# Reordering of the stage hand-overs, of the last pair before the output phase, and of the block reloads at the WO/W3 switch

A Trainium2 kernel in raw Bass for eight cores, reviewed for correctness before it was run.

## The reference

~~~python
import numpy as np
import jax
import jax.numpy as jnp
def _softmax(x, axis=-1):
    return jax.nn.softmax(x, axis=axis)
def _gelu(x):
    return jax.nn.gelu(x, approximate=True)
def _silu(x):
    return jax.nn.silu(x)
def _sigmoid(x):
    return jax.nn.sigmoid(x)
def _layernorm(x, axis=-1, eps=1e-5):
    m = jnp.mean(x, axis=axis, keepdims=True)
    v = jnp.var(x, axis=axis, keepdims=True)
    return (x - m) / jnp.sqrt(v + eps)
def _scatter_add(tgt, idx, src, axis=0):
    return tgt.at[idx].add(src)
def _segment_sum(src, seg, n):
    return jax.ops.segment_sum(src, seg, n)
kernel_name = 'mk_prb_d1_jaxref_2048_968005'
def setup_inputs(seed: int = 0):
    np.random.seed(seed)
    _w = jnp.asarray
    def _L0_attn_setup():
        import jax, jax.numpy as jnp
        import numpy as np
        HIDDEN = 2048
        INTER = 4096
        KCONV = 4096
        DT_RANK = 128
        SSM_N = 16
        B_SZ, SEQ = (2, 4096)
        key = jax.random.key(seed)
        ks = jax.random.split(key, 8)
        s = 0.02
        return {'hidden_states': jax.random.normal(ks[0], (B_SZ, SEQ, HIDDEN), jnp.float32), 'W_in': jax.random.normal(ks[1], (2 * INTER, HIDDEN), jnp.float32) * s, 'conv_w': jax.random.normal(ks[2], (INTER, KCONV), jnp.float32) * s, 'W_x': jax.random.normal(ks[3], (DT_RANK + 2 * SSM_N, INTER), jnp.float32) * s, 'W_dt': jax.random.normal(ks[4], (INTER, DT_RANK), jnp.float32) * s, 'b_dt': jax.random.normal(ks[5], (INTER,), jnp.float32) * s, 'D': jnp.ones((INTER,), jnp.float32), 'W_out': jax.random.normal(ks[6], (HIDDEN, INTER), jnp.float32) * s}
    _L0_attn_in = _L0_attn_setup()
    def _L0_ffn_setup():
        import jax, jax.numpy as jnp
        import numpy as np
        B, P = (32, 256)
        DIMS = [2048, 4096, 4096, 2048]
        key = jax.random.key(seed)
        ks = jax.random.split(key, 7)
        def lin(k, fan_out, fan_in):
            s = 1.0 / np.sqrt(fan_in)
            return jax.random.uniform(k, (fan_out, fan_in), jnp.float32, -s, s)
        return {'classifier_input': jax.random.normal(ks[0], (B, P, DIMS[0]), jnp.float32), 'W1': lin(ks[1], DIMS[1], DIMS[0]), 'b1': jax.random.uniform(ks[2], (DIMS[1],), jnp.float32, -0.02, 0.02), 'W2': lin(ks[3], DIMS[2], DIMS[1]), 'b2': jax.random.uniform(ks[4], (DIMS[2],), jnp.float32, -0.02, 0.02), 'W3': lin(ks[5], DIMS[3], DIMS[2]), 'b3': jax.random.uniform(ks[6], (DIMS[3],), jnp.float32, -0.02, 0.02)}
    _L0_ffn_in = _L0_ffn_setup()
    _d = {
        "L0_attn_hidden_states": _L0_attn_in["hidden_states"],
        "L0_attn_W_in": _L0_attn_in["W_in"],
        "L0_attn_conv_w": _L0_attn_in["conv_w"],
        "L0_attn_W_x": _L0_attn_in["W_x"],
        "L0_attn_W_dt": _L0_attn_in["W_dt"],
        "L0_attn_b_dt": _L0_attn_in["b_dt"],
        "L0_attn_D": _L0_attn_in["D"],
        "L0_attn_W_out": _L0_attn_in["W_out"],
        "L0_ffn_W1": _L0_ffn_in["W1"],
        "L0_ffn_b1": _L0_ffn_in["b1"],
        "L0_ffn_W2": _L0_ffn_in["W2"],
        "L0_ffn_b2": _L0_ffn_in["b2"],
        "L0_ffn_W3": _L0_ffn_in["W3"],
        "L0_ffn_b3": _L0_ffn_in["b3"],
    }
    _x0 = _d["L0_attn_hidden_states"]
    _d["L0_attn_hidden_states"] = jax.random.normal(jax.random.fold_in(jax.random.key(seed), 1), (1, 8192, 2048), dtype=_x0.dtype)
    del _x0
    return _d
def reference(L0_attn_hidden_states, L0_attn_W_in, L0_attn_conv_w, L0_attn_W_x, L0_attn_W_dt, L0_attn_b_dt, L0_attn_D, L0_attn_W_out, L0_ffn_W1, L0_ffn_b1, L0_ffn_W2, L0_ffn_b2, L0_ffn_W3, L0_ffn_b3):
    def _L0_attn_ref(hidden_states, W_in, conv_w, W_x, W_dt, b_dt, D, W_out):
        import jax, jax.numpy as jnp
        import numpy as np
        HIDDEN = 2048
        INTER = 4096
        KCONV = 4096
        DT_RANK = 128
        SSM_N = 16
        B_SZ, SEQ = (2, 4096)
        xz = jnp.einsum('bsh,ih->bsi', hidden_states, W_in)
        x, z = jnp.split(xz, 2, axis=-1)
        x = jnp.einsum('bsk,ik->bsi', x, conv_w)
        x_proj = jnp.einsum('bsi,pi->bsp', x, W_x)
        delta_raw = x_proj[..., :DT_RANK]
        B = x_proj[..., DT_RANK:DT_RANK + SSM_N]
        C = x_proj[..., DT_RANK + SSM_N:]
        delta = jax.nn.softplus(jnp.einsum('bsr,ir->bsi', delta_raw, W_dt))
        y = x * D
        z = jax.nn.silu(z)
        return jnp.einsum('bsi,hi->bsh', y * z, W_out)
    def _L0_ffn_ref(classifier_input, W1, b1, W2, b2, W3, b3):
        import jax, jax.numpy as jnp
        import numpy as np
        B, P = (32, 256)
        DIMS = [2048, 4096, 4096, 2048]
        x = classifier_input
        x = jax.nn.relu(jnp.einsum('bpd,hd->bph', x, W1) + b1)
        x = jax.nn.relu(jnp.einsum('bpd,hd->bph', x, W2) + b2)
        out = jnp.einsum('bpd,od->bpo', x, W3) + b3
        return out
    x = L0_attn_hidden_states
    xn = _layernorm(x, axis=-1)
    x = x + _L0_attn_ref(xn, L0_attn_W_in, L0_attn_conv_w, L0_attn_W_x, L0_attn_W_dt, L0_attn_b_dt, L0_attn_D, L0_attn_W_out) + _L0_ffn_ref(xn, L0_ffn_W1, L0_ffn_b1, L0_ffn_W2, L0_ffn_b2, L0_ffn_W3, L0_ffn_b3)
    return x
~~~

## The kernel before

This version passed the check below.

~~~python
import numpy as np
import ml_dtypes
from contextlib import ExitStack
import concourse.bass as bass
import concourse.mybir as mybir
from concourse.bass_utils import run_bass_kernel_spmd
F32 = mybir.dt.float32
F16 = mybir.dt.float16
BF16 = mybir.dt.bfloat16
AF = mybir.ActivationFunctionType
ALU = mybir.AluOpType
HID = 2048
INTER = 4096
SEQ = 8192
N_CORES = 8
TC = SEQ // N_CORES
NT = TC // 128
TH = 512
NPAIR = 16
NCH = 4
CW = 256
BLK = {"11": 0, "22": 1, "12": 2, "21": 3}
FM = [
    dict(w="WX", nk=8, kind="copy", dst="X1S", src=None),
    dict(w="WZ", nk=8, kind="silu", dst="ZS", src=None),
    dict(w="W1", nk=8, kind="relu", bcol=0, dst="H1S", src=None),
    dict(w="WC", nk=16, kind="gate", dst="GS", src="X1S"),
    dict(w="W2", nk=16, kind="relu", bcol=32, dst="H2S", src="H1S"),
]
TM = [
    dict(w="WO", src="GS", res="XB", dst="PS"),
    dict(w="W3", src="H2S", res="PS", dst="OUT"),
]
class Ctr:
    def __init__(self, name):
        self.name = name
        self.v = 0
        self.h = None
class Line:
    def __init__(self):
        self.ops = []
        self.met = {}
    def need(self, *toks):
        for t in toks:
            if t is None:
                continue
            c, v = t
            if self.met.get(c, 0) < v:
                self.met[c] = v
                self.ops.append(lambda e, c=c, v=v: e.wait_ge(c.h, v))
    def do(self, fn, c=None, n=1):
        if c is None:
            self.ops.append(fn)
            return None
        c.v += n
        self.ops.append(lambda e: fn(e).then_inc(c.h, n))
        return (c, c.v)
def build_program():
    nc = bass.Bass("TRN2", target_bir_lowering=False)
    dram = {}
    def din(name, shape, dt):
        dram[name] = nc.dram_tensor(name, shape, dt, kind="ExternalInput")
    din("X", [TC, HID], F32)
    for st in FM:
        din(st["w"], [128, NPAIR * 4 * st["nk"] * 128], F16)
    for st in TM:
        din(st["w"], [128, NCH * 4 * 16 * CW], F16)
    din("CONST", [128, 97], F32)
    din("IDH", [128, 128], BF16)
    din("BB3", [128, HID], F32)
    dram["OUT"] = nc.dram_tensor("OUT", [TC, HID], F32, kind="ExternalOutput")
    for name in ("X1S", "ZS", "H1S", "GS", "H2S"):
        dram[name] = nc.dram_tensor(name, [128, 4 * 16 * TH], BF16, kind="Internal")
    for name in ("XB", "PS"):
        dram[name] = nc.dram_tensor(name, [TC, HID], F32, kind="Internal")
    sp, pool, pe, dve, act = Line(), Line(), Line(), Line(), Line()
    ctrs = []
    def ctr(name):
        c = Ctr(name)
        ctrs.append(c)
        return c
    c_pe, c_act, c_dve, c_pool = ctr("pe"), ctr("act"), ctr("dve"), ctr("pool")
    c_wr = [ctr(f"wr{i}") for i in range(12)]
    c_wo = [ctr(f"wo{i}") for i in range(9)]
    c_xl = [ctr(f"xl{i}") for i in range(NT)]
    c_k = [ctr(f"k{i}") for i in range(2)]
    c_st = [ctr(f"st{i}") for i in range(3)]
    c_zl = [ctr(f"zl{i}") for i in range(3)]
    c_fl = [ctr(f"fl{i}") for i in range(7)]
    c_bx = [ctr(f"bx{i}") for i in range(2)]
    c_bs = [ctr(f"bs{i}") for i in range(2)]
    c_b3 = ctr("b3")
    c_rl = [ctr(f"rl{i}") for i in range(6)]
    c_rs = [ctr(f"rs{i}") for i in range(6)]
    with ExitStack() as ctx:
        def sb(name, cols, dt):
            return ctx.enter_context(nc.sbuf_tensor(name, [128, cols], dt))
        sF = sb("sF", 7 * 8192, BF16)
        sW = sb("sW", 9 * 4096, F16)
        sM = sb("sM", 5120, F32)
        sST = sb("sST", NT * 32, F32)
        sCN = sb("sCN", 97, F32)
        sID = sb("sID", 128, BF16)
        ps = [ctx.enter_context(nc.psum_tensor(f"ps{b}", [128, 512], F32)) for b in range(8)]
        for c in ctrs:
            c.h = ctx.enter_context(nc.semaphore(c.name))
        def f_at(slot, dt=BF16, lo=0, n=8192):
            ap = sF[:, slot * 8192 + lo:slot * 8192 + lo + n]
            return ap if dt == BF16 else ap.bitcast(dt)
        def f_f32(slot, half):
            return sF[:, slot * 8192 + half * 4096:slot * 8192 + (half + 1) * 4096].bitcast(F32)
        def e_buf(i):
            return sM[:, i * 512:(i + 1) * 512]
        def fbuf(i):
            return sM[:, 1024 + i * 512:1024 + (i + 1) * 512]
        def stg(i, q=None):
            ap = sM[:, 2048 + i * 1024:2048 + (i + 1) * 1024].bitcast(BF16)
            return ap if q is None else ap[:, q * 512:(q + 1) * 512]
        def ring(i):
            return sM[:, 2048 + i * 512:2048 + (i + 1) * 512]
        tk_cn = act.do(lambda e: e.dma_start(sCN[:], dram["CONST"][:]), c_k[0], 16)
        tk_id = act.do(lambda e: e.dma_start(sID[:], dram["IDH"][:]), c_k[1], 16)
        def xt(j):
            s = j % 6
            return f_f32(4 + s // 2, s % 2)
        def xtm(j):
            return sM[:, (j % 4) * 1024:(j % 4 + 1) * 1024].bitcast(BF16)
        tk_x = {}
        tk_norm = {}
        def load_x(j):
            if j >= 6:
                sp.need(tk_norm[j - 6])
            tk_x[j] = sp.do(lambda e: e.dma_start(xt(j), dram["X"][j * 128:(j + 1) * 128, :]),
                            c_xl[j], 16)
        pairs = [(si, p) for si in range(len(FM)) for p in range(NPAIR)]
        NG = len(pairs)
        gran = [None] * 18
        tk_wr = {}
        raw_at = {}
        def raw_base(g):
            nk = FM[pairs[g][0]]["nk"]
            return (g % 6) * 4096 if nk == 8 else ((g - 48) % 3) * 8192
        holder = [None] * 12
        next_w = [0]
        def load_ready(upto, ahead):
            while next_w[0] < min(NG, upto + 1 + ahead):
                g = next_w[0]
                n4 = 4 * FM[pairs[g][0]]["nk"] * 128
                places = range(raw_base(g) // 2048, (raw_base(g) + n4) // 2048)
                if any(holder[x] is not None and holder[x] > upto for x in places):
                    return
                load_w(g)
                for x in places:
                    holder[x] = g
                next_w[0] += 1
        def load_w(g):
            si, p = pairs[g]
            st = FM[si]
            nk = st["nk"]
            n = nk * 128
            base = raw_base(g)
            raw_at[g] = base
            g0, gn = base // 2048, 4 * n // 2048
            ci = 2 * (base // 4096)
            toks = []
            for a in range(2):
                sp.need(*[gran[x] for x in range(g0 + a * gn // 2, g0 + (a + 1) * gn // 2)])
                c0 = (p * 4 + 2 * a) * n
                toks.append(sp.do(
                    lambda e, a=a, c0=c0, base=base, n=n, w=st["w"]:
                    e.dma_start(sW[:, base + 2 * a * n:base + (2 * a + 2) * n],
                                dram[w][:, c0:c0 + 2 * n]),
                    c_wr[ci + a], 16))
            tk_wr[g] = toks
        def w_at(g, m):
            n = FM[pairs[g][0]]["nk"] * 128
            if m in (3, 7, 6, 4):
                c0 = raw_at[g] + {3: 0, 7: 1, 6: 2, 4: 3}[m] * n
            else:
                c0 = 24576 + (g % 2) * 6144 + {5: 0, 2: 1, 1: 2}[m] * 2048
            return c0, n
        tk_w = {}
        def w_op(line, c, out, a, b, sub):
            return line.do(lambda e: e.tensor_tensor(out, a, b, ALU.subtract if sub else ALU.add), c)
        def w_sum(g, m):
            c0, n = w_at(g, m)
            raw = [sW[:, raw_at[g] + i * n:raw_at[g] + (i + 1) * n] for i in range(4)]
            out = sW[:, c0:c0 + n]
            a, b, sub = {5: (0, 1, False), 2: (2, 3, False), 1: (0, 3, False),
                         6: (2, 0, True), 7: (1, 3, True)}[m]
            dve.need(tk_wr[g][0] if m == 5 else None, tk_wr[g][1] if m != 5 else None)
            if m in (5, 2, 1):
                dve.need(gran[c0 // 2048])
            else:
                dve.need(tk_w[(g, {6: 2, 7: 5}[m])], tk_w[(g, 1)])
            tk_w[(g, m)] = w_op(dve, c_dve, out, raw[a], raw[b], sub)
        form = {}
        form_tok = {}
        rawblk = {}
        def f_sum(si, m, out, a, b, sub, dt, nchunk, n, toks):
            got = []
            w = n // nchunk
            for i in range(nchunk):
                dve.need(*toks)
                o, x, y = (v[:, i * w:(i + 1) * w] for v in (out, a, b))
                got.append(w_op(dve, c_dve, o, x, y, sub))
            form[(si, m)] = out
            form_tok[(si, m)] = got
        tk_pe = {}
        def product(key, si, m, bank, g, extra):
            st = FM[si]
            nk = st["nk"]
            c0, _ = w_at(g, m)
            rhs = form[(si, m)]
            ftok = form_tok[(si, m)]
            per = nk // len(ftok)
            if m in (3, 4):
                pe.need(tk_wr[g][0 if m == 3 else 1])
            else:
                pe.need(tk_w[(g, m)])
            pe.need(*extra)
            first = m in (5, 2, 1)
            for k in range(nk):
                if k % per == 0:
                    pe.need(ftok[k // per])
                last = k == nk - 1
                def mm(e, k=k, st0=(first and k == 0), last=last):
                    return e.matmul(ps[bank][:], sW[:, c0 + k * 128:c0 + (k + 1) * 128],
                                    rhs[:, k * TH:(k + 1) * TH], start=st0, stop=last,
                                    skip_group_check=True)
                tk = pe.do(mm, c_pe if last else None)
            tk_pe[key] = tk
        for j in range(6):
            load_x(j)
        load_ready(-1, 1)
        tk_rstd, tk_evac, bank_tok = {}, {}, {}
        EVB = [0, 1, 2, 3]
        ev_n = [0]
        def stats_dve(j):
            sbase = j * 32
            dve.need(tk_x[j])
            for q in range(4):
                t = dve.do(lambda e, q=q: e.bn_stats(sST[:, sbase + q * 6:sbase + q * 6 + 6],
                                                     xt(j)[:, q * 512:(q + 1) * 512]), c_dve)
            dve.need(t)
            return dve.do(lambda e: e.bn_aggr(sST[:, sbase + 24:sbase + 26],
                                              sST[:, sbase:sbase + 24]), c_dve)
        def rstd_act(j, tok):
            sbase = j * 32
            act.need(tok, tk_cn)
            t = act.do(lambda e: e.activation(sST[:, sbase + 26:sbase + 27], sST[:, sbase + 25:sbase + 26],
                                              AF.Ln, bias=sCN[:, 96:97], scale=1.0), c_act)
            act.need(t)
            tk_rstd[j] = act.do(lambda e: e.activation(sST[:, sbase + 27:sbase + 28],
                                                       sST[:, sbase + 26:sbase + 27],
                                                       AF.Exp, bias=0.0, scale=-0.5), c_act)
        def norm_dve(j):
            sbase = j * 32
            dve.need(tk_rstd[j])
            if j >= 4:
                dve.need(tk_tr[j - 4])
            tk_norm[j] = dve.do(lambda e: e.tensor_scalar(
                xtm(j), xt(j), sST[:, sbase + 24:sbase + 25], sST[:, sbase + 27:sbase + 28],
                ALU.subtract, ALU.mult), c_dve)
        tk_tr = {}
        tr_tok = {}
        def transposes(j):
            pe.need(tk_norm[j], tk_id)
            for q in range(2):
                b = EVB[ev_n[0] % 4]
                pe.need(bank_tok.get(b))
                view = ps[b][:].bitcast(BF16)
                for kk in range(8):
                    k = q * 8 + kk
                    tok = pe.do(lambda e, k=k, kk=kk, view=view: e.transpose(
                        view[:, kk * 128:(kk + 1) * 128],
                        xtm(j)[:, k * 128:(k + 1) * 128], sID[:]), c_pe if kk == 7 else None)
                tr_tok[(j, q)] = (b, tok)
                ev_n[0] += 1
                evac_tr(j, q)
            tk_tr[j] = tok
        XN = {"22": (0, 0), "11": (0, 4096), "12": (2, 0), "21": (2, 4096)}
        def evac_tr(j, q):
            b, tok = tr_tok[(j, q)]
            blk = f"{q + 1}{j // 4 + 1}"
            s, lo = XN[blk]
            dst = f_at(s, F16, lo, 4096).rearrange("p (k t) -> p k t", k=8)[:, :, (j % 4) * 128:(j % 4 + 1) * 128]
            src = ps[b][:].bitcast(BF16).rearrange("p (k t) -> p k t", k=8)
            if q == 1 and j % 2 == 1:
                dve.need(tok)
                t = dve.do(lambda e: e.tensor_copy(dst, src), c_dve)
            else:
                act.need(tok)
                t = act.do(lambda e: e.activation(dst, src, AF.Copy, bias=0.0, scale=1.0), c_act)
            bank_tok[b] = t
            tk_evac.setdefault(blk, []).append(t)
        agg = {}
        agg[0] = stats_dve(0)
        rstd_act(0, agg[0])
        agg[1] = stats_dve(1)
        norm_dve(0)
        rstd_act(1, agg[1])
        transposes(0)
        for j in range(2, NT):
            agg[j] = stats_dve(j)
            norm_dve(j - 1)
            rstd_act(j, agg[j])
            transposes(j - 1)
            if j - 2 + 6 < NT:
                load_x(j - 2 + 6)
        norm_dve(NT - 1)
        transposes(NT - 1)
        load_ready(-1, 5)
        xn = {b: f_at(s, F16, lo, 4096) for b, (s, lo) in XN.items()}
        w_sum(0, 5)
        w_sum(0, 2)
        w_sum(0, 1)
        ev = tk_evac
        for si in range(3):
            form[(si, 5)], form_tok[(si, 5)] = xn["22"], [ev["22"][-1]]
            form[(si, 2)], form_tok[(si, 2)] = xn["11"], [ev["11"][-1]]
        x_in = {b: ev[b] for b in ev}
        def all_of(*bs):
            return [t for b in bs for t in x_in[b]]
        f_sum(0, 1, f_at(3, F16, 0, 4096), xn["11"], xn["22"], False, F16, 2, 4096, all_of("11", "22"))
        f_sum(0, 3, f_at(1, F16, 0, 4096), xn["12"], xn["22"], True, F16, 2, 4096, all_of("12", "22"))
        f_sum(0, 4, f_at(1, F16, 4096, 4096), xn["21"], xn["11"], True, F16, 2, 4096, all_of("21", "11"))
        f_sum(0, 6, xn["12"], xn["12"], xn["11"], False, F16, 2, 4096, [form_tok[(0, 3)][-1]])
        f_sum(0, 7, xn["21"], xn["21"], xn["22"], False, F16, 2, 4096, [form_tok[(0, 4)][-1]])
        for si in (1, 2):
            for m in (1, 3, 4, 6, 7):
                form[(si, m)], form_tok[(si, m)] = form[(0, m)], form_tok[(0, m)]
        for b in ("22", "11"):
            pe.need(*x_in[b])
        pe.need(*[bank_tok[b] for b in EVB])
        tk_bs = {}
        tk_ba = {}
        def xb_load(j):
            i = j % 2
            if j == 0:
                pool.need(*[tk_norm[x] for x in range(NT)])
                t = pool.do(lambda e: e.dma_start(f_f32(5, 0), dram["BB3"][:]), c_b3, 16)
                tk_bs["b3"] = t
            if j >= 2:
                pool.need(tk_bs[j - 2])
            tk_bs[("l", j)] = pool.do(lambda e: e.dma_start(f_f32(4, i), dram["X"][j * 128:(j + 1) * 128, :]),
                                      c_bx[i], 16)
        def xb_add(j):
            i = j % 2
            pool.need(tk_bs["b3"], tk_bs[("l", j)])
            t = pool.do(lambda e: e.tensor_tensor(f_f32(4, i), f_f32(4, i), f_f32(5, 0), ALU.add), c_pool)
            pool.need(t)
            tk_bs[j] = pool.do(lambda e: e.dma_start(dram["XB"][j * 128:(j + 1) * 128, :], f_f32(4, i)),
                               c_bs[i], 16)
        tk_s2, tk_d, tk_e, tk_c22, tk_c11 = {}, {}, {}, {}, {}
        tk_o = {}
        tk_store = {}
        tk_z = {}
        stored = {}
        bank_a, bank_b, bank_c = {}, {}, {}
        def banks(g):
            s = g % 2
            return 3 * s, 3 * s + 1, 3 * s + 2
        def snap_b(g):
            _, b, _ = banks(g)
            act.need(tk_pe[(g, 2)], tk_c11.get(g - 2), tk_o.get((g - 2, "11")), tk_c22.get(g - 2))
            tk_s2[g] = act.do(lambda e: e.activation(e_buf(g % 2), ps[b][:], AF.Copy, bias=0.0, scale=1.0), c_act)
        def make_d(g):
            a, _, _ = banks(g)
            dve.need(tk_s2[g], tk_pe[(g, 5)])
            tk_d[g] = dve.do(lambda e: e.tensor_tensor(e_buf(g % 2), ps[a][:], e_buf(g % 2), ALU.add), c_dve)
        def make_e(g):
            _, _, c = banks(g)
            dve.need(tk_d[g], tk_pe[(g, 1)])
            tk_e[g] = dve.do(lambda e: e.tensor_tensor(e_buf(g % 2), ps[c][:], e_buf(g % 2), ALU.subtract), c_dve)
        def bias_of(st, p, half):
            col = st["bcol"] + half * 16 + p
            return sCN[:, col:col + 1]
        def d_of(p, half):
            return sCN[:, 64 + half * 16 + p:65 + half * 16 + p]
        def free_stage(line, g):
            line.need(tk_store.get(g - 3))
        def emit_final(g, blk, src, tok):
            si, p = pairs[g]
            st = FM[si]
            half = int(blk[0]) - 1
            dst = stg(g % 3, BLK[blk])
            kind = st["kind"]
            if kind == "gate":
                dve.need(tok, tk_z[g])
                tk_o[(g, blk)] = dve.do(lambda e: e.scalar_tensor_tensor(
                    dst, src, d_of(p, half), dst, ALU.mult, ALU.mult), c_dve)
                return
            act.need(tok)
            free_stage(act, g)
            if kind == "copy":
                fn = lambda e: e.activation(dst, src, AF.Copy, bias=0.0, scale=1.0)
            elif kind == "silu":
                fn = lambda e: e.activation(dst, src, AF.Silu, bias=0.0, scale=1.0)
            else:
                fn = lambda e: e.activation(dst, src, AF.Relu, bias=bias_of(st, p, half), scale=1.0)
            tk_o[(g, blk)] = act.do(fn, c_act)
        def close(g, m):
            a, b, _ = banks(g)
            si, p = pairs[g]
            direct = FM[si]["kind"] == "copy"
            blk = "22" if m == 6 else "11"
            bank = a if m == 6 else b
            dve.need(tk_pe[(g, m)], tk_e[g])
            if direct:
                free_stage(dve, g)
                out = stg(g % 3, BLK[blk])
            elif m == 6:
                dve.need(tk_o.get((g - 2, "22")))
                out = fbuf(g % 2)
            else:
                out = e_buf(g % 2)
            t = dve.do(lambda e: e.tensor_tensor(out, ps[bank][:], e_buf(g % 2), ALU.add), c_dve)
            (tk_c22 if m == 6 else tk_c11)[g] = t
            if direct:
                tk_o[(g, blk)] = t
            else:
                emit_final(g, blk, out, t)
        def store_pair(g):
            si, p = pairs[g]
            d = dram[FM[si]["dst"]][:, :].rearrange("p (b k t) -> p b k t", b=4, k=16)[:, :, p, :]
            pool.need(*[tk_o[(g, b)] for b in BLK])
            tk_store[g] = pool.do(
                lambda e: e.dma_start(d, stg(g % 3).rearrange("p (b t) -> p b t", b=4)), c_st[g % 3], 16)
            stored[FM[si]["dst"]] = [tk_store[x] for x in range(max(0, g - 2), g + 1)]
        def load_z(g):
            si, p = pairs[g]
            s = dram["ZS"][:, :].rearrange("p (b k t) -> p b k t", b=4, k=16)[:, :, p, :]
            pool.need(tk_store.get(g - 3), *stored["ZS"])
            tk_z[g] = pool.do(
                lambda e: e.dma_start(stg(g % 3).rearrange("p (b t) -> p b t", b=4), s), c_zl[g % 3], 16)
        SLOT = {3: {5: 4, 2: 5, 1: 0, 6: 6, 7: 3, 3: 1, 4: 2}}
        def follow(cur):
            return {5: cur[5], 2: cur[2], 1: cur[1], 6: cur[3], 7: cur[4], 3: cur[6], 4: cur[7]}
        for s in (4, 5, 6):
            SLOT[s] = follow(SLOT[s - 1])
        SRC = {3: "X1S", 4: "H1S", 5: "GS", 6: "H2S"}
        LAND = {"22": 5, "11": 2, "12": 6, "21": 7}
        tk_raw = {}
        def load_blk(s, blk, toks):
            slot = SLOT[s][LAND[blk]]
            pool.need(*toks)
            pool.need(*stored[SRC[s]])
            o = BLK[blk] * 8192
            tk_raw[(s, blk)] = pool.do(lambda e: e.dma_start(f_at(slot), dram[SRC[s]][:, o:o + 8192]),
                                       c_fl[slot], 16)
        def new_forms(s, m, toks=()):
            def at(x):
                return f_at(SLOT[s][LAND[x]])
            if m in (5, 2):
                blk = {5: "22", 2: "11"}[m]
                form[(s, m)], form_tok[(s, m)] = at(blk), [tk_raw[(s, blk)]]
                return
            a, b, sub = {1: ("11", "22", False), 3: ("12", "22", True), 4: ("21", "11", True),
                         6: ("12", "11", False), 7: ("21", "22", False)}[m]
            need = [tk_raw[(s, a)], tk_raw[(s, b)], *toks]
            if m == 6:
                need.append(form_tok[(s, 3)][-1])
            if m == 7:
                need.append(form_tok[(s, 4)][-1])
            f_sum(s, m, f_at(SLOT[s][m]), at(a), at(b), sub, BF16, 4, 8192, need)
        def phase_a(g):
            si, _ = pairs[g]
            a, b, c = banks(g)
            product((g, 5), si, 5, a, g, [tk_c22.get(g - 2)])
            product((g, 2), si, 2, b, g, [tk_c11.get(g - 2), tk_s2.get(g - 2)])
            product((g, 1), si, 1, c, g, [tk_e.get(g - 2)])
            n = FM[si]["nk"] * 128
            for m in (5, 2, 1):
                gran[w_at(g, m)[0] // 2048] = tk_pe[(g, m)]
        def phase_b(g):
            si, _ = pairs[g]
            a, b, _ = banks(g)
            product((g, 3), si, 3, a, g, [tk_d[g]])
            product((g, 4), si, 4, b, g, [tk_s2[g]])
        def phase_c(g):
            si, _ = pairs[g]
            a, b, _ = banks(g)
            product((g, 6), si, 6, a, g, [tk_o[(g, "12")]])
            product((g, 7), si, 7, b, g, [tk_o[(g, "21")]])
            n4 = 4 * FM[si]["nk"] * 128
            for x in range(raw_at[g] // 2048, (raw_at[g] + n4) // 2048):
                gran[x] = tk_pe[(g, 7)]
        def is_last(g):
            return g + 1 == NG or pairs[g + 1][0] != pairs[g][0]
        out_first = {}
        for g in range(NG):
            si, p = pairs[g]
            st = FM[si]
            kind = st["kind"]
            s_next = si + 1
            phase_a(g)
            if g > 0:
                phase_c(g - 1)
            snap_b(g)
            if g + 1 < NG:
                w_sum(g + 1, 5)
                w_sum(g + 1, 2)
            make_d(g)
            if g + 1 < NG:
                w_sum(g + 1, 1)
            make_e(g)
            w_sum(g, 6)
            w_sum(g, 7)
            first = p == 0 and si >= 3
            if g > 0:
                close(g - 1, 6)
            if first:
                new_forms(si, 3, [tk_pe[(g - 1, 6)]])
            if g > 0:
                close(g - 1, 7)
            if first:
                new_forms(si, 4, [tk_pe[(g - 1, 7)]])
                new_forms(si, 6)
                new_forms(si, 7)
            phase_b(g)
            a, b, _ = banks(g)
            emit_final(g, "12", ps[a][:], tk_pe[(g, 3)])
            emit_final(g, "21", ps[b][:], tk_pe[(g, 4)])
            load_ready(g - 1, 6)
            last = is_last(g)
            tail = last and si >= 2
            if tail and si >= 3:
                load_blk(s_next, "22", [tk_pe[(g, 5)]])
                load_blk(s_next, "11", [tk_pe[(g, 2)]])
            if tail and si == 2:
                load_blk(s_next, "21", [tk_pe[(g, 1)]])
            if g > 0:
                store_pair(g - 1)
            if tail and si >= 3:
                load_blk(s_next, "12", [tk_pe[(g, 3)]])
                load_blk(s_next, "21", [tk_pe[(g, 4)]])
            if si == 2 and p == 8:
                bg = [tk_bs[6], tk_bs[7], tk_ba.get(7)]
                load_blk(3, "22", bg)
                load_blk(3, "11", bg)
                load_blk(3, "12", bg)
            if g < 16 and g % 2 == 1:
                xb_load(g // 2)
            if 1 < g <= 16 and g % 2 == 0:
                xb_add(g // 2 - 1)
            if g + 1 < NG and FM[pairs[g + 1][0]]["kind"] == "gate":
                load_z(g + 1)
            if tail:
                new_forms(s_next, 5)
                new_forms(s_next, 2)
                if g + 1 < NG:
                    new_forms(s_next, 1, [tk_pe[(g, 1)]] if si >= 3 else [tk_pe[(g, 5)], tk_pe[(g, 2)]])
        L = NG - 1
        def slot_toks(i):
            return [gran[2 * i], gran[2 * i + 1]]
        base_of = {g: raw_at[g] // 4096 for g in (L - 2, L - 1, L)}
        order = [base_of[L - 2], base_of[L - 2] + 1, base_of[L - 1], base_of[L - 1] + 1, 6, 7, 8]
        late = [base_of[L], base_of[L] + 1]
        wslot = {}
        wtok = {}
        wfree = {}
        def o_at(i):
            return sW[:, i * 4096:(i + 1) * 4096]
        def o_load(si, c, key, slot):
            a, b = int(key[0]) - 1, int(key[1]) - 1
            c0 = ((c * 2 + a) * 2 + b) * 4096
            sp.need(*wfree[slot])
            wslot[(si, c, key)] = slot
            wtok[(si, c, key)] = sp.do(
                lambda e: e.dma_start(o_at(slot), dram[TM[si]["w"]][:, c0:c0 + 4096]), c_wo[slot], 16)
        def o_sum(si, c, m, slot=None):
            x, y, sub = {5: ("11", "12", False), 2: ("21", "22", False), 1: ("11", "22", False),
                         6: ("21", "11", True), 7: ("12", "22", True)}[m]
            ax, ay = o_at(wslot[(si, c, x)]), o_at(wslot[(si, c, y)])
            toks = [wtok[(si, c, x)], wtok[(si, c, y)]]
            if slot is None:
                slot = wslot[(si, c, x)]
                toks += [wtok[(si, c, {6: 2, 7: 5}[m])][-1], wtok[(si, c, 1)][-1]]
            else:
                toks += wfree[slot]
            out = o_at(slot)
            wslot[(si, c, m)] = slot
            got = []
            for i in range(2):
                dve.need(*toks)
                got.append(w_op(dve, c_dve, out[:, i * 2048:(i + 1) * 2048], ax[:, i * 2048:(i + 1) * 2048],
                                ay[:, i * 2048:(i + 1) * 2048], sub))
            wtok[(si, c, m)] = got
        phase_c(L)
        close(L, 6)
        close(L, 7)
        store_pair(L)
        a_l, b_l, c_l = banks(L)
        a_k, b_k, c_k = banks(L - 1)
        OB = {"A": [6, 7], "B": [a_k, b_k], "C": [c_k, c_l]}
        ob_tok = {6: [], 7: [], a_k: [tk_c22[L - 1]], b_k: [tk_c11[L - 1]], c_k: [tk_e[L - 1]], c_l: [tk_e[L]]}
        def o_product(si, c, m, extra):
            s = 5 + si
            bs = OB[{5: "A", 3: "A", 6: "A", 2: "B", 4: "B", 7: "B", 1: "C"}[m]]
            key = {3: "11", 4: "22"}.get(m, m)
            w = o_at(wslot[(si, c, key)])
            wt = wtok[(si, c, key)]
            wts = wt if isinstance(wt, list) else [wt]
            lhs = form[(s, m)]
            ftok = form_tok[(s, m)]
            per = 16 // len(ftok)
            wper = 16 // len(wts)
            for u in range(2):
                pe.need(*extra(u))
                for tp in (2 * u, 2 * u + 1):
                    lo = (tp % 2) * CW
                    for k in range(16):
                        if tp == 0 and k % per == 0:
                            pe.need(ftok[k // per])
                        if tp == 0 and k % wper == 0:
                            pe.need(wts[k // wper])
                        last = k == 15
                        start = m in (5, 2, 1) and k == 0 and tp % 2 == 0
                        def mm(e, tp=tp, k=k, start=start, last=last, bank=bs[u], lo=lo):
                            return e.matmul(ps[bank][:, lo:lo + CW],
                                            lhs[:, k * TH + tp * 128:k * TH + (tp + 1) * 128],
                                            w[:, k * CW:(k + 1) * CW], start=start, stop=last,
                                            skip_group_check=True)
                        t = pe.do(mm, c_pe if last and tp % 2 == 1 else None)
                tk_pe[("o", si, c, m, u)] = t
            wfree[wslot[(si, c, key)]] = [t]
        e_start = [t for g in (L - 1, L) for t in (tk_c22.get(g), tk_c11.get(g), tk_o.get((g, "22")), tk_o.get((g, "11")))]
        ot = {}
        items = [(si, c, m, u) for si in range(2) for c in range(NCH) for m in (3, 4, 6, 7) for u in range(2)]
        tk_rl, tk_ro, tk_rst = {}, {}, {}
        ps_stored = []
        def place(name, si, c, m, u):
            ih, th = {3: (0, 1), 4: (1, 0), 6: (1, 1), 7: (0, 0)}[m]
            r0 = th * 512 + u * 256
            c0 = ih * 1024 + c * CW
            return dram[name][r0:r0 + 256, c0:c0 + CW].rearrange("(b p) i -> p b i", b=2)
        def r_load(n):
            si, c, m, u = items[n]
            i = n % 6
            if n < 6:
                pool.need(*[tk_store[x] for x in (L, L - 1, L - 2)])
            else:
                pool.need(tk_rst[n - 6])
            if si == 1:
                pool.need(tk_rst[n - 32])
            if n == 0:
                pool.need(tk_bs[6], tk_bs[7])
            src = place(TM[si]["res"], si, c, m, u)
            tk_rl[n] = pool.do(lambda e: e.dma_start(ring(i).rearrange("p (b i) -> p b i", b=2), src), c_rl[i], 16)
        def r_store(n):
            si, c, m, u = items[n]
            i = n % 6
            pool.need(tk_ro[n])
            dst = place(TM[si]["dst"], si, c, m, u)
            tk_rst[n] = pool.do(lambda e: e.dma_start(dst, ring(i).rearrange("p (b i) -> p b i", b=2)), c_rs[i], 16)
        def o_snap(si, c, u):
            act.need(tk_pe[("o", si, c, 2, u)], ot.get(("c11", u)))
            if (si, c) == (0, 0):
                act.need(*e_start)
            ot[("s2", u)] = act.do(lambda e: e.activation(e_buf(u), ps[OB["B"][u]][:], AF.Copy,
                                                          bias=0.0, scale=1.0), c_act)
        def o_d(si, c, u):
            dve.need(ot[("s2", u)], tk_pe[("o", si, c, 5, u)])
            ot[("d", u)] = dve.do(lambda e: e.tensor_tensor(e_buf(u), ps[OB["A"][u]][:], e_buf(u), ALU.add), c_dve)
        def o_e(si, c, u):
            dve.need(ot[("d", u)], tk_pe[("o", si, c, 1, u)])
            ot[("e", u)] = dve.do(lambda e: e.tensor_tensor(e_buf(u), ps[OB["C"][u]][:], e_buf(u),
                                                            ALU.subtract), c_dve)
        def o_close(n):
            si, c, m, u = items[n]
            r = ring(n % 6)
            bank = ps[OB["A" if m in (3, 6) else "B"][u]][:]
            if m in (3, 4):
                dve.need(tk_pe[("o", si, c, m, u)], tk_rl[n])
                tk_ro[n] = dve.do(lambda e: e.tensor_tensor(r, bank, r, ALU.add), c_dve)
                return
            out = fbuf(u) if m == 6 else e_buf(u)
            dve.need(tk_pe[("o", si, c, m, u)], ot[("e", u)], ot.get(("f", u)) if m == 6 else None)
            if n < 8:
                dve.need(*e_start)
            t = dve.do(lambda e: e.tensor_tensor(out, bank, e_buf(u), ALU.add), c_dve)
            dve.need(t, tk_rl[n])
            tk_ro[n] = dve.do(lambda e: e.tensor_tensor(r, out, r, ALU.add), c_dve)
            if m == 6:
                ot[("c22", u)] = t
                ot[("f", u)] = tk_ro[n]
            else:
                ot[("c11", u)] = tk_ro[n]
        for i in range(9):
            wfree[i] = [t for t in slot_toks(i) if t is not None]
        def o_prepare(si, c, slots):
            for key, s in zip(("11", "12", "21", "22"), slots[:4]):
                o_load(si, c, key, s)
            return slots[4:7]
        chunks = [(si, c) for si in range(2) for c in range(NCH)]
        sum_slots = {}
        def refresh(slots):
            for s in slots:
                wfree[s] = [t for t in slot_toks(s) if t is not None]
        refresh(order)
        sum_slots[0] = o_prepare(0, 0, order)
        o_sum(0, 0, 5, sum_slots[0][0])
        new_forms(5, 1, [tk_pe[(L, 1)]])
        PREF = 4
        def phase_oa(x):
            si, c = chunks[x]
            def free_of(which, key):
                return lambda u: ob_tok[OB[which][u]] if x == 0 else [ot[(key, u)]]
            ex5, ex2, ex1 = free_of("A", "c22"), free_of("B", "c11"), free_of("C", "e")
            o_product(si, c, 5, ex5)
            if x == 0:
                o_sum(si, c, 2, sum_slots[x][1])
            o_product(si, c, 2, ex2)
            if x == 0:
                o_sum(si, c, 1, sum_slots[x][2])
            o_product(si, c, 1, ex1)
        for x, (si, c) in enumerate(chunks):
            s = 5 + si
            n0 = 8 * x
            if x == 0:
                for n in range(PREF):
                    r_load(n)
            phase_oa(x)
            for u in range(2):
                o_snap(si, c, u)
                o_d(si, c, u)
            o_sum(si, c, 6)
            for u in range(2):
                o_e(si, c, u)
            o_sum(si, c, 7)
            if x == 0:
                new_forms(5, 3, [tk_pe[(L, 6)]])
                new_forms(5, 4, [tk_pe[(L, 7)]])
                new_forms(5, 6)
                new_forms(5, 7)
            o_product(si, c, 3, lambda u: [ot[("d", u)]])
            o_product(si, c, 4, lambda u: [ot[("s2", u)]])
            nxt = x + 1 < len(chunks)
            if nxt:
                mine = [wslot[(si, c, k)] for k in (5, 2, 1, "11", "22")]
                if x == 0:
                    spare = late
                slots = spare + mine
                sum_slots[x + 1] = o_prepare(*chunks[x + 1], slots)
            switch = c == NCH - 1 and si == 0
            if switch:
                load_blk(6, "22", [tk_pe[("o", si, c, 5, 1)]])
                load_blk(6, "11", [tk_pe[("o", si, c, 2, 1)]])
            for i in range(4):
                o_close(n0 + i)
                r_store(n0 + i)
                if n0 + i + PREF < len(items):
                    r_load(n0 + i + PREF)
            if switch:
                load_blk(6, "12", [tk_pe[("o", si, c, 3, 1)]])
                load_blk(6, "21", [tk_pe[("o", si, c, 4, 1)]])
                new_forms(6, 5)
                new_forms(6, 2)
                new_forms(6, 1, [tk_pe[("o", si, c, 1, 1)]])
            if nxt:
                o_sum(*chunks[x + 1], 5, sum_slots[x + 1][0])
            o_product(si, c, 6, lambda u: [tk_ro[n0 + u]])
            o_product(si, c, 7, lambda u: [tk_ro[n0 + 2 + u]])
            spare = [wslot[(si, c, 6)], wslot[(si, c, 7)]]
            for i in range(4, 8):
                o_close(n0 + i)
                r_store(n0 + i)
                if n0 + i + PREF < len(items):
                    r_load(n0 + i + PREF)
                if i == 5:
                    if nxt:
                        o_sum(*chunks[x + 1], 2, sum_slots[x + 1][1])
                    if switch:
                        new_forms(6, 3, [tk_pe[("o", si, c, 6, 1)]])
            if nxt:
                o_sum(*chunks[x + 1], 1, sum_slots[x + 1][2])
            if switch:
                new_forms(6, 4, [tk_pe[("o", si, c, 7, 1)]])
                new_forms(6, 6)
                new_forms(6, 7)
        for n in range(len(items) - 6, len(items)):
            pool.need(tk_rst[n])
        block = ctx.enter_context(nc.Block())
        @block.sync
        def _(e):
            for fn in sp.ops:
                fn(e)
        @block.gpsimd
        def _(e):
            for fn in pool.ops:
                fn(e)
        @block.tensor
        def _(e):
            for fn in pe.ops:
                fn(e)
        @block.vector
        def _(e):
            for fn in dve.ops:
                fn(e)
        @block.scalar
        def _(e):
            for fn in act.ops:
                fn(e)
    return nc
def _stage_pairs(W, nk):
    return np.ascontiguousarray(
        W.reshape(2, 16, 128, 2, nk, 128).transpose(5, 1, 0, 3, 4, 2).reshape(128, 16 * 4 * nk * 128)
    ).astype(np.float16)
def _stage_chunks(W):
    return np.ascontiguousarray(
        W.reshape(2, NCH, CW, 2, 16, 128).transpose(5, 1, 0, 3, 4, 2).reshape(128, NCH * 4 * 16 * CW)
    ).astype(np.float16)
def kernel(**inputs):
    X = np.asarray(inputs["L0_attn_hidden_states"], np.float32).reshape(SEQ, HID)
    W_in = np.asarray(inputs["L0_attn_W_in"], np.float32)
    conv_w = np.asarray(inputs["L0_attn_conv_w"], np.float32)
    W_out = np.asarray(inputs["L0_attn_W_out"], np.float32)
    D = np.asarray(inputs["L0_attn_D"], np.float32)
    W1 = np.asarray(inputs["L0_ffn_W1"], np.float32)
    b1 = np.asarray(inputs["L0_ffn_b1"], np.float32)
    W2 = np.asarray(inputs["L0_ffn_W2"], np.float32)
    b2 = np.asarray(inputs["L0_ffn_b2"], np.float32)
    W3 = np.asarray(inputs["L0_ffn_W3"], np.float32)
    b3 = np.asarray(inputs["L0_ffn_b3"], np.float32)
    _unused = (inputs["L0_attn_W_x"], inputs["L0_attn_W_dt"],
               inputs["L0_attn_b_dt"])
    del _unused
    consts = np.zeros((128, 97), np.float32)
    consts[:, 96] = 1e-5
    consts[:, 0:32] = b1.reshape(32, 128).T
    consts[:, 32:64] = b2.reshape(32, 128).T
    consts[:, 64:96] = D.reshape(32, 128).T
    shared = {
        "WX": _stage_pairs(W_in[:INTER], 8), "WZ": _stage_pairs(W_in[INTER:], 8),
        "W1": _stage_pairs(W1, 8), "WC": _stage_pairs(conv_w, 16), "W2": _stage_pairs(W2, 16),
        "WO": _stage_chunks(W_out), "W3": _stage_chunks(W3),
        "CONST": consts, "IDH": np.eye(128, dtype=np.float32).astype(ml_dtypes.bfloat16),
        "BB3": np.ascontiguousarray(np.broadcast_to(b3, (128, HID))),
    }
    nc = build_program()
    in_maps = []
    for c in range(N_CORES):
        in_maps.append({"X": np.ascontiguousarray(X[c * TC:(c + 1) * TC]), **shared})
    res = run_bass_kernel_spmd(nc, in_maps, core_ids=list(range(N_CORES)))
    out = np.concatenate([np.asarray(r["OUT"]) for r in res.results], axis=0)
    return out.reshape(1, SEQ, HID).astype(np.float32)
~~~

## The change

The change keeps TensorE busy where one stage ends and the next begins. At the first pair of stages 3 and 4 the previous pair's products 6 and 7 run between products 2 and 1, so that VectorE can build the new operand forms earlier. The last pair's products 6 and 7 are likewise tucked into the first output chunk through `finish_pairs`, behind output products 5 and 2. The four block loads for the W3 stage move from the gpsimd queue to the sync queue, between the weight loads, and forms 6 and 7 are built when their chunk begins.

~~~diff
--- before.py
+++ after.py
@@ -441,14 +441,14 @@
             SLOT[s] = follow(SLOT[s - 1])
         SRC = {3: "X1S", 4: "H1S", 5: "GS", 6: "H2S"}
         LAND = {"22": 5, "11": 2, "12": 6, "21": 7}
         tk_raw = {}
-        def load_blk(s, blk, toks):
+        def load_blk(s, blk, toks, q=pool):
             slot = SLOT[s][LAND[blk]]
-            pool.need(*toks)
-            pool.need(*stored[SRC[s]])
+            q.need(*toks)
+            q.need(*stored[SRC[s]])
             o = BLK[blk] * 8192
-            tk_raw[(s, blk)] = pool.do(lambda e: e.dma_start(f_at(slot), dram[SRC[s]][:, o:o + 8192]),
+            tk_raw[(s, blk)] = q.do(lambda e: e.dma_start(f_at(slot), dram[SRC[s]][:, o:o + 8192]),
                                        c_fl[slot], 16)
         def new_forms(s, m, toks=()):
             def at(x):
                 return f_at(SLOT[s][LAND[x]])
@@ -463,13 +463,15 @@
                 need.append(form_tok[(s, 3)][-1])
             if m == 7:
                 need.append(form_tok[(s, 4)][-1])
             f_sum(s, m, f_at(SLOT[s][m]), at(a), at(b), sub, BF16, 4, 8192, need)
-        def phase_a(g):
+        def phase_a(g, between=None):
             si, _ = pairs[g]
             a, b, c = banks(g)
             product((g, 5), si, 5, a, g, [tk_c22.get(g - 2)])
             product((g, 2), si, 2, b, g, [tk_c11.get(g - 2), tk_s2.get(g - 2)])
+            if between is not None:
+                phase_c(between)
             product((g, 1), si, 1, c, g, [tk_e.get(g - 2)])
             n = FM[si]["nk"] * 128
             for m in (5, 2, 1):
                 gran[w_at(g, m)[0] // 2048] = tk_pe[(g, m)]
@@ -493,36 +495,50 @@
             si, p = pairs[g]
             st = FM[si]
             kind = st["kind"]
             s_next = si + 1
-            phase_a(g)
-            if g > 0:
-                phase_c(g - 1)
-            snap_b(g)
-            if g + 1 < NG:
+            first = p == 0 and si >= 3
+            if first:
+                phase_a(g, between=g - 1)
+                snap_b(g)
+                if si == 3:
+                    new_forms(si, 3, [tk_pe[(g - 1, 4)]])
                 w_sum(g + 1, 5)
                 w_sum(g + 1, 2)
-            make_d(g)
-            if g + 1 < NG:
+                make_d(g)
+                close(g - 1, 6)
+                if si != 3:
+                    new_forms(si, 3, [tk_pe[(g - 1, 6)]])
+                close(g - 1, 7)
+                new_forms(si, 4, [tk_pe[(g - 1, 7)]])
+                make_e(g)
                 w_sum(g + 1, 1)
-            make_e(g)
-            w_sum(g, 6)
-            w_sum(g, 7)
-            first = p == 0 and si >= 3
-            if g > 0:
-                close(g - 1, 6)
-            if first:
-                new_forms(si, 3, [tk_pe[(g - 1, 6)]])
-            if g > 0:
-                close(g - 1, 7)
-            if first:
-                new_forms(si, 4, [tk_pe[(g - 1, 7)]])
+                w_sum(g, 6)
+                w_sum(g, 7)
                 new_forms(si, 6)
-                new_forms(si, 7)
+            else:
+                phase_a(g)
+                if g > 0:
+                    phase_c(g - 1)
+                snap_b(g)
+                if g + 1 < NG:
+                    w_sum(g + 1, 5)
+                    w_sum(g + 1, 2)
+                make_d(g)
+                if g + 1 < NG:
+                    w_sum(g + 1, 1)
+                make_e(g)
+                w_sum(g, 6)
+                w_sum(g, 7)
+                if g > 0:
+                    close(g - 1, 6)
+                    close(g - 1, 7)
             phase_b(g)
             a, b, _ = banks(g)
             emit_final(g, "12", ps[a][:], tk_pe[(g, 3)])
             emit_final(g, "21", ps[b][:], tk_pe[(g, 4)])
+            if first:
+                new_forms(si, 7)
             load_ready(g - 1, 6)
             last = is_last(g)
             tail = last and si >= 2
             if tail and si >= 3:
@@ -586,16 +602,13 @@
                 dve.need(*toks)
                 got.append(w_op(dve, c_dve, out[:, i * 2048:(i + 1) * 2048], ax[:, i * 2048:(i + 1) * 2048],
                                 ay[:, i * 2048:(i + 1) * 2048], sub))
             wtok[(si, c, m)] = got
-        phase_c(L)
-        close(L, 6)
-        close(L, 7)
-        store_pair(L)
         a_l, b_l, c_l = banks(L)
         a_k, b_k, c_k = banks(L - 1)
         OB = {"A": [6, 7], "B": [a_k, b_k], "C": [c_k, c_l]}
         ob_tok = {6: [], 7: [], a_k: [tk_c22[L - 1]], b_k: [tk_c11[L - 1]], c_k: [tk_e[L - 1]], c_l: [tk_e[L]]}
+        e_start = []
         def o_product(si, c, m, extra):
             s = 5 + si
             bs = OB[{5: "A", 3: "A", 6: "A", 2: "B", 4: "B", 7: "B", 1: "C"}[m]]
             key = {3: "11", 4: "22"}.get(m, m)
@@ -624,9 +637,8 @@
                                             skip_group_check=True)
                         t = pe.do(mm, c_pe if last and tp % 2 == 1 else None)
                 tk_pe[("o", si, c, m, u)] = t
             wfree[wslot[(si, c, key)]] = [t]
-        e_start = [t for g in (L - 1, L) for t in (tk_c22.get(g), tk_c11.get(g), tk_o.get((g, "22")), tk_o.get((g, "11")))]
         ot = {}
         items = [(si, c, m, u) for si in range(2) for c in range(NCH) for m in (3, 4, 6, 7) for u in range(2)]
         tk_rl, tk_ro, tk_rst = {}, {}, {}
         ps_stored = []
@@ -688,11 +700,12 @@
             else:
                 ot[("c11", u)] = tk_ro[n]
         for i in range(9):
             wfree[i] = [t for t in slot_toks(i) if t is not None]
-        def o_prepare(si, c, slots):
+        def o_prepare(si, c, slots, then=lambda key: None):
             for key, s in zip(("11", "12", "21", "22"), slots[:4]):
                 o_load(si, c, key, s)
+                then(key)
             return slots[4:7]
         chunks = [(si, c) for si in range(2) for c in range(NCH)]
         sum_slots = {}
         def refresh(slots):
@@ -701,85 +714,95 @@
         refresh(order)
         sum_slots[0] = o_prepare(0, 0, order)
         o_sum(0, 0, 5, sum_slots[0][0])
         new_forms(5, 1, [tk_pe[(L, 1)]])
+        o_sum(0, 0, 2, sum_slots[0][1])
+        o_sum(0, 0, 1, sum_slots[0][2])
         PREF = 4
+        def finish_pairs():
+            phase_c(L)
+            close(L, 6)
+            new_forms(5, 3, [tk_pe[(L, 6)]])
+            close(L, 7)
+            store_pair(L)
+            e_start.extend(t for g in (L - 1, L) for t in (tk_c22[g], tk_c11[g], tk_o[(g, "22")], tk_o[(g, "11")]))
         def phase_oa(x):
             si, c = chunks[x]
             def free_of(which, key):
                 return lambda u: ob_tok[OB[which][u]] if x == 0 else [ot[(key, u)]]
-            ex5, ex2, ex1 = free_of("A", "c22"), free_of("B", "c11"), free_of("C", "e")
-            o_product(si, c, 5, ex5)
+            o_product(si, c, 5, free_of("A", "c22"))
+            o_product(si, c, 2, free_of("B", "c11"))
             if x == 0:
-                o_sum(si, c, 2, sum_slots[x][1])
-            o_product(si, c, 2, ex2)
-            if x == 0:
-                o_sum(si, c, 1, sum_slots[x][2])
-            o_product(si, c, 1, ex1)
+                finish_pairs()
+            o_product(si, c, 1, free_of("C", "e"))
+        def close_items(x, which):
+            for i in which:
+                n = 8 * x + i
+                o_close(n)
+                r_store(n)
+                if n + PREF < len(items):
+                    r_load(n + PREF)
         for x, (si, c) in enumerate(chunks):
             s = 5 + si
             n0 = 8 * x
+            phase_oa(x)
             if x == 0:
                 for n in range(PREF):
                     r_load(n)
-            phase_oa(x)
             for u in range(2):
                 o_snap(si, c, u)
                 o_d(si, c, u)
-            o_sum(si, c, 6)
+            if x == 0:
+                new_forms(5, 4, [tk_pe[(L, 7)]])
             for u in range(2):
                 o_e(si, c, u)
-            o_sum(si, c, 7)
-            if x == 0:
-                new_forms(5, 3, [tk_pe[(L, 6)]])
-                new_forms(5, 4, [tk_pe[(L, 7)]])
-                new_forms(5, 6)
-                new_forms(5, 7)
+            if c == 0:
+                new_forms(s, 6)
+            o_sum(si, c, 6)
             o_product(si, c, 3, lambda u: [ot[("d", u)]])
             o_product(si, c, 4, lambda u: [ot[("s2", u)]])
             nxt = x + 1 < len(chunks)
+            switch = c == NCH - 1 and si == 0
             if nxt:
                 mine = [wslot[(si, c, k)] for k in (5, 2, 1, "11", "22")]
                 if x == 0:
                     spare = late
                 slots = spare + mine
-                sum_slots[x + 1] = o_prepare(*chunks[x + 1], slots)
-            switch = c == NCH - 1 and si == 0
+                after = {}
+                if switch:
+                    after = {"12": ("22", 5), "21": ("11", 2)}
+                sum_slots[x + 1] = o_prepare(*chunks[x + 1], slots, lambda key: [
+                    load_blk(6, blk, [tk_pe[("o", si, c, m, 1)]], sp) for blk, m in [after[key]]] if key in after else None)
+                if switch:
+                    load_blk(6, "12", [tk_pe[("o", si, c, 3, 1)]], sp)
+                    load_blk(6, "21", [tk_pe[("o", si, c, 4, 1)]], sp)
+            if c == 0:
+                close_items(x, (0, 1))
+                o_sum(si, c, 7)
+                new_forms(s, 7)
+                close_items(x, (2, 3))
+            else:
+                o_sum(si, c, 7)
+                close_items(x, (0, 1, 2, 3))
             if switch:
-                load_blk(6, "22", [tk_pe[("o", si, c, 5, 1)]])
-                load_blk(6, "11", [tk_pe[("o", si, c, 2, 1)]])
-            for i in range(4):
-                o_close(n0 + i)
-                r_store(n0 + i)
-                if n0 + i + PREF < len(items):
-                    r_load(n0 + i + PREF)
-            if switch:
-                load_blk(6, "12", [tk_pe[("o", si, c, 3, 1)]])
-                load_blk(6, "21", [tk_pe[("o", si, c, 4, 1)]])
                 new_forms(6, 5)
                 new_forms(6, 2)
                 new_forms(6, 1, [tk_pe[("o", si, c, 1, 1)]])
             if nxt:
                 o_sum(*chunks[x + 1], 5, sum_slots[x + 1][0])
             o_product(si, c, 6, lambda u: [tk_ro[n0 + u]])
             o_product(si, c, 7, lambda u: [tk_ro[n0 + 2 + u]])
             spare = [wslot[(si, c, 6)], wslot[(si, c, 7)]]
-            for i in range(4, 8):
-                o_close(n0 + i)
-                r_store(n0 + i)
-                if n0 + i + PREF < len(items):
-                    r_load(n0 + i + PREF)
-                if i == 5:
-                    if nxt:
-                        o_sum(*chunks[x + 1], 2, sum_slots[x + 1][1])
-                    if switch:
-                        new_forms(6, 3, [tk_pe[("o", si, c, 6, 1)]])
+            close_items(x, (4, 5))
+            if nxt:
+                o_sum(*chunks[x + 1], 2, sum_slots[x + 1][1])
+            close_items(x, (6, 7))
+            if switch:
+                new_forms(6, 3, [tk_pe[("o", si, c, 6, 1)]])
             if nxt:
                 o_sum(*chunks[x + 1], 1, sum_slots[x + 1][2])
             if switch:
                 new_forms(6, 4, [tk_pe[("o", si, c, 7, 1)]])
-                new_forms(6, 6)
-                new_forms(6, 7)
         for n in range(len(items) - 6, len(items)):
             pool.need(tk_rst[n])
         block = ctx.enter_context(nc.Block())
         @block.sync
~~~

## The check

The check is the build for the chip, then a run in the instruction-level simulator with its race detector on. The run must end, and the outputs must be finite and agree with the reference within bounds. The ways it can end:

A. it passes
B. a data race: two accesses to the same memory (SBUF, PSUM or DRAM) that nothing orders, a PSUM bank conflict among them
C. a semaphore race: a wait that different increments can meet, or an increment or clear that is not ordered with a wait and can change what the wait sees
D. deadlock or hang: instructions wait on each other for ever, whether the build finds the cycle, the simulator stops, or the run times out
E. NaN or inf turns up in an output or on the way
F. wrong values: finite, but they differ from the reference by more than the check allows
G. a read of memory that was never written or still holds another tile's data, or an access out of bounds
H. the build refuses the kernel: no space, an operand or instruction that the hardware rules do not allow, or a check of the builder such as low-precision accumulation
I. the chip stops the program with an error

## The review, before the run

**Weight slots at the start of the output phase (least trust).** `sW` is reused as nine 4096-column slots, and `wfree[slot]` holds the tokens that `o_load` waits for with `sp.need(*wfree[slot])`. These tokens are copied out of `gran` by `for i in range(9): wfree[i] = [...]` and by `refresh(order)`.

With L = 79, the raw bases are:
- Pair 77: (29 % 3) * 8192 = 16384, slots 4 and 5.
- Pair 78: base 0, slots 0 and 1.
- Pair 79: (31 % 3) * 8192 = 8192, slots 2 and 3.

So `order = [4,5,0,1,6,7,8]` and `late = [2,3]`.

Only `phase_c(79)` sets `gran[4..7]` to `tk_pe[(79,7)]`. The old code called it before the `wfree` loop. The new code calls it in `finish_pairs`, inside `phase_oa(0)`, after the copy. When the copy runs, `gran[4..7]` still holds pair 76's token, because (28 % 3) is also 1. `refresh(order)` does not cover slots 2 and 3, and nothing refreshes `late` afterwards. Chunk 0 uses neither slot, so `o_product` does not replace the entries either.

At x = 0, `slots = spare + mine` is [2,3,6,7,8,4,1]. Chunk 1's "11" therefore loads into slot 2 and "12" into slot 3, each waiting only for `(76,7)`. Python emits these loads after output products 3 and 4, but SP is a separate stream. Its strongest earlier PE wait is `(78,7)`, from chunk 0's loads into slots 0 and 1.

PE order there is (79,5), (79,2), (79,1), (78,6), (78,7), (79,3), (79,4), output 5 and 2, (79,6), (79,7). SP can overwrite columns 8192–16383 while the last four pair products still read them. It also has no order with the in-place `w_sum(79,6)` and `w_sum(79,7)` on VectorE. The wait needed is `(79,7)`, eight PE increments later. Wrong values would follow too, but the unordered access is the first thing to report.

**Stage hand-over, pairs 48 and 64.**
- Stage 2's forms 3 and 4 share feature slot 1, and `new_forms(si, 3, [tk_pe[(g - 1, 4)]])` waits for the later reader. Safe.
- At pair 64, form 3 goes to slot 6, freed by `(63,6)`, and form 4 to slot 3, freed by `(63,7)`. Safe.
- Forms 6 and 7 work in place and wait for forms 3 and 4 through `form_tok`. Form 7 is now built after `emit_final`, before `phase_c(g)` is emitted one trip later. Safe.
- PE's order 5, 2, (g-1,6), (g-1,7), 1 and VectorE's order make_d, close 6, close 7, make_e form no cycle. Every wait points to an earlier entry.
- PSUM: consecutive pairs use banks 0–2 and 3–5. The `tk_c22`, `tk_c11`, `tk_s2` and `tk_e` waits on g-2 remain.

**Output phase, other resources.**
- Banks 6 and 7 are fresh. Banks 0 and 1 wait for `tk_c22[78]` and `tk_c11[78]`; banks 2 and 5 wait for the two `tk_e`. `phase_c(79)` uses 3 and 4. Safe.
- `e_start` is filled in `finish_pairs` before `o_snap` or `o_close` reads it.
- The ring reuses staging, but `store_pair(L)` is emitted before `r_load(0)`, which waits for the last three stores.
- Slots 6, 7 and 8 have current `gran` tokens, because `phase_a(79)` ran earlier.

**Block loads on SP.** `c_fl[4]`, `c_fl[5]`, `c_fl[1]` and `c_fl[2]` now receive increments from two queues. Each SP load waits for a PE product that follows the earlier load's completion. `stored["H2S"]` is waited for on SP. No semaphore race or deadlock is visible.

**Shapes and numerics.** Operands, dtypes and signs are unchanged, and every form is defined in Python before its product.

Chances: A 3%, B 91%, C 1%, D 2%, E 0.5%, F 1.5%, G 0.5%, H 0.3%, I 0.2%.

Forecast: B

## The result

The version failed with a data race.

~~~text
RaceCondition: Single-core race (core 0)
WRITE(sW) without proper synchronization with prior op READ(sW) which is DVE instruction #881, but this WRITE is only synchronized with DVE instructions through #878. The current op is SDMA packets on HWDGE queue of SP (qSPDynamicHW) engines 0,1,2,3,4,5,6,7,8,9,10,11,12,13,14,15 (#172 on engine 0).
Prior Instruction I-13404 : DVE TensorTensor out=[dt.float16@sW_set+12288:[[36864, 128], [1, 2048]]] in=[dt.float16@sW_set+12288:[[36864, 128], [1, 2048]], dt.float16@sW_set+8192:[[36864, 128], [1, 2048]]] op=AluOpType.subtract  update:S[dve]++1
Current Instruction I-299 :  SP DMACopy out=[dt.float16@sW_set+8192:[[36864, 128], [1, 4096]]] in=[dt.float16@WO_set+16384:[[65536, 128], [1, 4096]]] queue=qSPDynamicHW mode=Copy oob_is_err=True cce_op=AluOpType.bypass single_packet=False ant_dge_precooked=True  update:S[wo2]+=16
~~~

## The repair

A later version passed the same check. Against the failing version:

~~~diff
--- before.py
+++ after.py
@@ -87,6 +87,7 @@
     c_st = [ctr(f"st{i}") for i in range(3)]
     c_zl = [ctr(f"zl{i}") for i in range(3)]
     c_fl = [ctr(f"fl{i}") for i in range(7)]
+    c_hl = [ctr(f"hl{i}") for i in range(4)]
     c_bx = [ctr(f"bx{i}") for i in range(2)]
     c_bs = [ctr(f"bs{i}") for i in range(2)]
     c_b3 = ctr("b3")
@@ -444,11 +445,12 @@
         tk_raw = {}
         def load_blk(s, blk, toks, q=pool):
             slot = SLOT[s][LAND[blk]]
+            c = c_fl[slot] if q is pool else c_hl[BLK[blk]]
             q.need(*toks)
             q.need(*stored[SRC[s]])
             o = BLK[blk] * 8192
             tk_raw[(s, blk)] = q.do(lambda e: e.dma_start(f_at(slot), dram[SRC[s]][:, o:o + 8192]),
-                                       c_fl[slot], 16)
+                                       c, 16)
         def new_forms(s, m, toks=()):
             def at(x):
                 return f_at(SLOT[s][LAND[x]])
@@ -724,6 +726,7 @@
             new_forms(5, 3, [tk_pe[(L, 6)]])
             close(L, 7)
             store_pair(L)
+            refresh(late)
             e_start.extend(t for g in (L - 1, L) for t in (tk_c22[g], tk_c11[g], tk_o[(g, "22")], tk_o[(g, "11")]))
         def phase_oa(x):
             si, c = chunks[x]
~~~

## Which parts matter

Each of these was run through the same check:

- only the part of the repair at lines 90 to 90 (from `c_bx = [ctr(f"bx{i}") for i in range(2)]`) of the failing version: failed with a data race, as before
- the repair without its part at lines 727 to 727 (from `e_start.extend(t for g in (L - 1, L) for t in (tk_c22[g], tk_c11[g], t`) of the failing version: failed with a data race, as before

## Why

**What the message names.** The write is `I-299`, an SP load from `WO` offset 16384 to `sW` column 8192, updating `wo2`. In `o_load`, `c0 = ((c * 2 + a) * 2 + b) * 4096` gives 16384 for c = 1 and key "11". So this is chunk 1's first weight load, into slot 2.

The read is `I-13404`, a subtract with output and first input at 12288 and second input at 8192, 2048 columns wide. Pair 79 has raw base 8192 and n = 2048. `w_sum(g, 6)` computes raw block 2 minus raw block 0 in place, at 12288 and 8192. So the read is `w_sum(79, 6)`.

**Why nothing orders them.** `o_load` waits only for `wfree[slot]`. Slots 2 and 3 are columns 8192–16383, that is `gran[4]` to `gran[7]`. Pairs 76 and 79 share this base, since 28 and 31 both leave remainder 1 modulo 3. Only `phase_c(79)` sets these entries to `tk_pe[(79,7)]`.

The old code ran `phase_c(L)` before the `for i in range(9):` loop filled `wfree`. The change moved it into `finish_pairs`, which is traced later, inside `phase_oa(0)`. The copy for slots 2 and 3 therefore holds `tk_pe[(76,7)]`. `refresh(order)` covers slots 4, 5, 0, 1, 6, 7 and 8, not `late = [2, 3]`.

At x = 0, `slots = spare + mine` starts with 2 and 3. The "11" load goes to slot 2 with a wait that was met long before.

**Why "only through #878".** If #881 is `w_sum(79, 6)`, counting back along the VectorE line gives #880 `make_e(79)`, #879 `make_d(79)` and #878 `close(77, 7)`. SP's strongest earlier wait is `tk_pe[(78,7)]`, from chunk 0's loads into slots 0 and 1. On TensorE, product (78,7) follows product (79,2), which waits for `tk_c11[77]`, the token of `close(77, 7)`. So SP knows of #878 and nothing later.

**What removes it.** `refresh(late)` in `finish_pairs` copies `gran` again after `phase_c(L)`. Both slots then wait for `tk_pe[(79,7)]`. Products (79,6) and (79,7) wait for `tk_w[(79,6)]` and `tk_w[(79,7)]`, so this one token also covers the VectorE sums, as well as the four TensorE products that read the raw region. It is a real ordering and cures the fault rather than silencing the check.

The repair without that line still failed with a data race, although it kept the `c_hl` semaphores and their use in `load_blk`. The `c_hl` declaration alone also failed. The `c_hl` lines therefore do not cure this race.

**What is not settled.** `refresh(late)` on its own was not run, so whether the checker would then have objected to `c_fl` being incremented from both the gpsimd and the SP queues is not shown. By the code, each SP load waits for an output product that comes after the earlier load on that semaphore was consumed, so no two increments of one `c_fl` appear to be in flight together. The need for `c_hl` remains open.

## On a chip

Yes, most likely: the Trainium skill's architecture overview says engines run in parallel and unsynchronised access to the same memory is a real hazard. By the code, the SP loads may replace pair 79's weights in slots 2 and 3 before products (79,6) and (79,7) read them, which would give wrong values in the last pair of H2S with no error raised. This was not run on a chip.

## The review in hindsight

The review chose B and named the exact accesses. The deciding step was to compare when `gran` is written with when it is copied: "The new code calls it in `finish_pairs`, inside `phase_oa(0)`, after the copy." It had also worked out the bases, which gave pair 76's stale token for slots 2 and 3 and showed that `refresh(order)` leaves them out.

Its claim that SP's "strongest earlier PE wait is `(78,7)`" is borne out by the tool. That wait reaches VectorE only up to `close(77, 7)`, three instructions before `w_sum(79, 6)`, and the message reports #878 against #881. It also named the in-place `w_sum(79,6)` as an unordered party, which is the read in the message.

Its verdict that the block loads on SP show no semaphore race is neither confirmed nor refuted. The repair gives them separate semaphores, but no run applied `refresh(late)` without that part.

## What to carry to other kernels

When a kernel keeps its ordering tokens in build-time tables, moving a producer later in the code can leave an earlier copy of the table stale. For every moved call, list the table entries it writes, find every place that copies them, and check that each copy still comes after. Then work out which older token each copied entry holds, and include entries reserved for later use, such as slots first loaded in the next chunk.
